# A change to a kernel

A Trainium2 kernel in raw Bass. Each change is traced through the code before it is run; then its result is given, and at the end why.

## The inputs

From the reference program:

~~~python
kernel_name = 'mk_hybrid_d1_jaxref_r8_97f304'
~~~

The reference program's inputs, by name, type and shape:

~~~text
L0_attn_a_x: float32 [4, 1024, 128]
L0_attn_a_Wqkv: float32 [128, 384]
L0_attn_a_Wo: float32 [128, 128]
L0_attn_a_bo: float32 [128]
L0_attn_b_Wq: float32 [128, 1024]
L0_attn_b_Wk: float32 [128, 1024]
L0_attn_b_Wv: float32 [128, 1024]
L0_attn_b_Wo: float32 [1024, 128]
L0_attn_b_bo: float32 [128]
L0_attn_b_rel_pos_bias: float32 [16, 128]
L0_ffn_w_gate: int32 [384, 128]
L0_ffn_w_up: int32 [384, 128]
L0_ffn_w_down: int32 [128, 384]
~~~

## The kernel

This version passes the check below. Parts that the changes do not touch are left out, as marked.

~~~python
import numpy as np
import concourse.bass as bass
from concourse import mybir
from concourse.alu_op_type import AluOpType as ALU
from contextlib import ExitStack
F32 = mybir.dt.float32
BF16 = mybir.dt.bfloat16
I32 = mybir.dt.int32
ACT = mybir.ActivationFunctionType
AX = mybir.AxisListType
ds = bass.ds
P = 128
B, T, D = 4, 1024, 128
NT = B * T // P
CH = 512
NC = B * T // CH
TPC = CH // P
NQ = T // P
HEADS = 16
HD_A = D // HEADS
HD_B = 64
HID = 384
NH = HID // P
EPS = 1e-5
W_SCALE = float(np.float32(1.0 / 127.0))
LOW = -3.0e38
RANGE = 128
LROW = 3 * RANGE
G4 = 4
UNITS = B * HEADS // G4
NPROD = 9
ROW_M = NPROD * HD_A
ROWS = 96
VW = HD_A + 1
VU = NQ * G4 * VW
PAIRS = HEADS // 2
ITERS = B * PAIRS
def tok_tiles(x):
    return x.rearrange("b (n p) d -> p (b n) d", p=P)
def rope_tables():
    half = HD_A // 2
    inv = (np.float32(1.0) / np.power(np.float32(10000.0), np.arange(half, dtype=np.float32) / np.float32(half))).astype(np.float32)
    ang = (np.arange(T, dtype=np.float32)[:, None] * inv[None, :]).astype(np.float32)
    both = np.stack([np.cos(ang.astype(np.float64)), np.sin(ang.astype(np.float64))])
    return np.ascontiguousarray(np.repeat(both, 2, axis=-1).transpose(0, 2, 1)).astype(np.float32)
# ... lines 46 to 59 stand in the diff
        lrow = sb("bias_rows", [HEADS, LROW])
        stat = sb("stat", [P, TPC, 6])
        mv = sb("mean_var", [P, TPC, 2])
# ... lines 63 to 75 stand in the diff
        lrow_ready, lrow_stored = sem("lrow_ready"), sem("lrow_stored")
        stats_done, aggr_done, var_ready, rstd_ready = sem("stats_done"), sem("aggr_done"), sem("var_ready"), sem("rstd_ready")
        xn_ready, xn_T, xnT_ready = sem("xn_ready"), sem("xn_T"), sem("xnT_ready")
        qk_mm, v_mm, v_stored = sem("qk_mm"), sem("v_mm"), sem("v_stored")
        rope_read, q_ready, p1_ready, rest_ready, p2_ready, split_done = (
            sem("rope_read"), sem("q_ready"), sem("p1_ready"), sem("rest_ready"), sem("p2_ready"), sem("split_done"))
# ... lines 82 to 95 stand in the diff
                sp.dma_start(relrow[:, :], rel).then_inc(rel_loaded, 16)
# ... lines 97 to 158 stand in the diff
                        dst = vb[:, u * VU:u * VU + TPC * G4 * VW].rearrange("p (t j w) -> p t j w", t=TPC, j=G4)[:, :, :, 0:HD_A]
# ... lines 160 to 178 stand in the diff
                    wait_alone(dve, stats_done, n + 1, g.seen_dve)
                    for t in range(TPC):
                        ins = dve.bn_aggr(mv[:, t, :], stat[:, t, :])
                    ins.then_inc(aggr_done, 1)
                    dve.wait_ge(aggr_done, n + 1)
# ... lines 184 to 247 stand in the diff
          ([(5, 4, 1, 0), (7, 4, 3, 1)], [(0, 1, 1, 2, 5), (1, 1, 3, 2, 7)])]
BEFORE += [([(qt, 0, TPC, 0)], [(0, 1, TPC, 1, qt)]) for qt in range(TPC, NQ)]
FIRST_PASS = DIAGONALS + BEFORE
KINDS = 3
SECOND_PASS = [(qc, kt, max(0, kt * P - qc * CH)) for qc in range(T // CH) for kt in range((qc + 1) * TPC)]
STEPS = len(SECOND_PASS)
DIAG_STEPS = [s for s, (qc, kt, _) in enumerate(SECOND_PASS) if kt >= qc * TPC]
TILES = G4 * len(FIRST_PASS)
# ... lines 256 to 268 left out
PLACES = interleave()
EARLY = PLACES[-1][1]
def rope_attention(nc, g):
# ... lines 272 to 278 stand in the diff
        m_all = sb("row_max_joined", [P, G4 * NQ])
        mneg = sb("neg_max_parts", [P, 3, G4 * NQ], BF16)
        mrest = sb("max_rest", [P, G4 * NQ])
        mrow = sb("max_rows", [3 * G4 * NQ, P], BF16)
# ... lines 283 to 291 stand in the diff
        mx_set, diag_zeroed = sem("mx_set"), sem("diag_zeroed")
        v_unit, s2_done, exp_done, pv_done = sem("v_unit"), sem("s2_done"), sem("exp_done"), sem("pv_done")
        o_cleared, o_out, o_T, o_in, o_rden, o_norm = (
            sem("o_cleared"), sem("o_out"), sem("o_T"), sem("o_in"), sem("o_rden"), sem("o_norm"))
        bank = lambda n, k=1: g.ps[:, n * CH:(n + k) * CH]
# ... lines 297 to 301 left out
        def q_side(i):
            return stack[i][:, 0, :, :]
        def k_side(i):
            return stack[i][:, 1, :, :]
# ... lines 306 to 328 stand in the diff
                def half(u, i, ahead):
# ... lines 330 to 336 stand in the diff
                    for k in range(3):
                        half(v * 3 + (k + 1), (k + 1) % 3, True)
                half(UNITS - 3, (UNITS - 3) % 3, True)
                half(UNITS - 2, (UNITS - 2) % 3, True)
                for i in range(3):
# ... lines 342 to 349 stand in the diff
                        for x in range(2):
                            wait_alone(pool, exp_done, u * (2 * STEPS) + (2 * s + x + 1), g.seen_pool)
                            block_ = pt[s % 3][:, 2 * x:2 * x + 2, off:off + P]
                            pool.affine_select(out=block_, in_=block_, compare_op=ALU.is_ge, fill=0.0, base=0,
                                               pattern=[[0, 2], [1, P]], channel_multiplier=-1).then_inc(diag_zeroed, 1)
# ... lines 355 to 358 left out
                def normalise(u, n, qc):
                    wait_alone(pool, o_rden, n + 1, g.seen_pool)
                    first = (u // 4) * (NQ * D) + (u % 4) * (G4 * HD_A) + qc * (TPC * D)
                    out = g.O[:, ds(first, TPC * D)].rearrange("p (t c) -> p t c", t=TPC)[:, :, 0:G4 * HD_A]
                    pool.tensor_tensor(out.rearrange("p t (j d) -> p t j d", j=G4), o_raw[:, :, :, 0:HD_A],
                                       rden[:, :, :].unsqueeze(3).broadcast_to([P, TPC, G4, HD_A]), ALU.mult).then_inc(o_norm, 1)
# ... lines 365 to 369 left out
            def _(act):
                def values(u, i):
                    act.wait_ge(pv_done, STEPS * (u - 2) if not isinstance(u, int) else max(0, STEPS * (u - 2)))
                    act.copy(vu[i][:, :, :, :].rearrange("p t j w -> p (t j w)"), g.V[:, ds(u * VU, VU)]).then_inc(v_unit, 1)
                def o_back(n):
# ... lines 375 to 377 left out
                    act.copy(o_raw[:, :, :, :], psX.rearrange("p (t j w) -> p t j w", t=TPC, j=G4)[:, :, :, 0:VW]).then_inc(o_in, 1)
                def o_evac(n, pv):
# ... lines 380 to 382 left out
                    act.copy(oT[:, :], psO).then_inc(o_out, 1)
                def half(u, i, first, ahead):
                    if ahead:
                        values(u + 1, (i + 1) % 3)
                    for s, (qc, kt, off) in enumerate(SECOND_PASS):
                        for x in range(2):
# ... lines 389 to 391 left out
                            act.activation(pt[s % 3][:, 2 * x:2 * x + 2, off:CH], psS[x][:, :, off:CH], ACT.Exp,
                                           scale=float(HD_A) ** -0.5).then_inc(exp_done, 1)
# ... lines 394 to 403 left out
                def max_row(u):
                    act.wait_ge(m_T, u + 1)
                    act.wait_ge(m_loaded, 16 * u)
                    act.copy(mrow[:, :], psX[0:3 * G4 * NQ, 0:P // 2].bitcast(BF16)).then_inc(m_row, 1)
                act.copy(vu[0][:, :, :, :].rearrange("p t j w -> p (t j w)"), g.V[:, 0:VU]).then_inc(v_unit, 1)
# ... lines 409 to 419 left out
            def _(dve):
                def banks(u, lo, hi):
                    for n in range(lo, hi):
                        h, (_, reductions) = n // len(FIRST_PASS), FIRST_PASS[n % len(FIRST_PASS)]
                        dve.wait_ge(p1_done, u * TILES + (n + 1))
                        for col, tiles, w, kind, qt in reductions:
                            src = ps1[n % 2][:, col * P:(col + tiles * w) * P].rearrange("p (t k) -> p t k", t=tiles)
                            ins = dve.reduce_max(mx[:, kind, h, qt:qt + tiles], src, AX.X)
                        ins.then_inc(p1_max, 1)
                def split_max(u):
                    dve.wait_ge(p1_max, TILES * (u + 1))
                    dve.reduce_max(m_all[:, :], mx[:, :, :, :].rearrange("p k h q -> p (h q) k"), AX.X).then_inc(joined, 1)
# ... lines 432 to 435 left out
                    dve.tensor_scalar(mneg[:, 0, :], m, -1.0, None, ALU.mult).then_inc(mneg1, 1)
                    dve.wait_ge(mneg1, u + 1)
                    dve.scalar_tensor_tensor(mrest[:, :], m, -1.0, mneg[:, 0, :], ALU.mult, ALU.subtract).then_inc(mrest1, 1)
# ... lines 439 to 441 left out
                    dve.tensor_tensor(mneg[:, 2, :], mrest[:, :], mneg[:, 1, :], ALU.subtract).then_inc(mneg3, 1)
# ... lines 443 to 457 left out
                dve.memset(mx[:, :, :, :], LOW).then_inc(mx_set, 1)
# ... lines 459 to 472 left out
            def _(pe):
                def loaded(i, n):
                    pe.wait_ge(st_loaded[i], n * (16 * 19))
# ... lines 476 to 518 left out
                def max_transposed(u):
# ... lines 520 to 522 left out
                    pe.transpose(psX[0:3 * G4 * NQ, 0:P // 2].bitcast(BF16), mneg[:, :, :].rearrange("p s n -> p (s n)"), g.identb[:, :]).then_inc(m_T, 1)
                def half(u, i, first, ahead=True, after=True, filled=0):
                    pe.wait_ge(m_loaded, 16 * (u + 1))
                    for s in range(STEPS):
                        for slot in range(SLOTS_1):
                            if slot < 2:
                                scores2(u, i, s, slot, first)
                            elif s > 0:
                                weighted(u, i, s - 1, first)
                            elif not first:
# ... lines 533 to 535 left out
                            elif after and s >= LATER:
# ... lines 537 to 539 left out
                        if s == 1 and not first:
                            o_transposed(u * 2 - 1, lambda: pe.wait_ge(m_row, u + 1))
                        if s == TPC + 1:
# ... lines 543 to 550 stand in the diff
                scores1(0, 0, 0, TILES)
                max_transposed(0)
                loaded(1, 1)
                scores1(1, 1, 0, EARLY)
                half(0, 0, True, filled=1)
                with pe.Fori(0, (UNITS - 4) // 3) as v:
                    for k in range(3):
                        half(v * 3 + (k + 1), (k + 1) % 3, False, filled=v + ((k + 3) // 3 + 1))
                half(UNITS - 3, (UNITS - 3) % 3, False, filled=(UNITS - 1) // 3 + 1)
                half(UNITS - 2, (UNITS - 2) % 3, False, True, False)
                half(UNITS - 1, (UNITS - 1) % 3, False, False, False)
                weighted(UNITS - 1, (UNITS - 1) % 3, STEPS - 1, False)
                o_transposed(2 * UNITS - 1, lambda: pe.wait_ge(o_in, 2 * UNITS - 1))
def ffn(nc, g, second, out):
    with ExitStack() as c:
        tag = "2" if second else "1"
        sb = lambda name, shape, dt=F32: c.enter_context(nc.sbuf_tensor(name + tag, shape, dt))
        sem = lambda name: g.ctx.enter_context(nc.semaphore(name + tag))
# ... lines 569 to 582 left out
        xnT = sb("f_xnT", [P, CH])
# ... lines 584 to 587 left out
        att_loaded, att_T, attT_ready, added_mm, xb_ready = (
            sem("att_loaded"), sem("att_T"), sem("attT_ready"), sem("added_mm"), sem("xb_ready"))
        xc_ready, stats_done, aggr_done, var_ready, rstd_ready, xn_ready = (
            sem("xc_ready"), sem("f_stats"), sem("f_aggr"), sem("f_var"), sem("f_rstd"), sem("f_xn"))
        xn_T, xnT_ready, gate_mm, up_mm, silu_done, h_ready = (
            sem("f_xn_T"), sem("f_xnT"), sem("gate_mm"), sem("up_mm"), sem("silu_done"), sem("h_ready"))
        y_mm, y_ready, y_T, x2_ready, x_kept = sem("y_mm"), sem("y_ready"), sem("y_T"), sem("x2_ready"), sem("x_kept")
        stats2_done, aggr2_done, var2_ready, rstd2_ready, xe_ready, xe_T, xeT_ready = (
            sem("e_stats"), sem("e_aggr"), sem("e_var"), sem("e_rstd"), sem("e_xn"), sem("e_T"), sem("e_xnT"))
        bank = lambda n: g.ps[:, n * CH:(n + 1) * CH]
        psG, psU = [bank(0), bank(1)], [bank(2), bank(3)]
        psY, psF, psA, psT = bank(4), bank(5), bank(6), bank(7)
# ... lines 600 to 602 left out
        def run(eng, front, body):
            front(0, 0)
            body(0, 0, True, True)
            with eng.Fori(0, (NC - 2) // 2) as v:
                for k in range(2):
                    body(v * 2 + (k + 1), (k + 1) % 2, False, True)
            body(NC - 1, (NC - 1) % 2, False, False)
        with nc.Block() as block:
            @block.sync
            def _(sp):
                def load(n):
                    sp.wait_ge(att_T, n)
                    src = g.yT if second else g.O
                    sp.dma_start(att[:, :], src[:, ds(n * CH, CH)]).then_inc(att_loaded, 16)
                def keep(n):
                    sp.wait_ge(x2_ready, n + 1)
                    if second:
                        dst = tok_tiles(out)[:, ds(n * TPC, TPC), :]
                        sp.dma_start(dst, x2[:, :, :]).then_inc(x_kept, 16)
                    else:
                        sp.dma_start(g.X[:, ds(n * TPC, TPC), :], x2[:, :, :]).then_inc(x_kept, 16)
# ... lines 624 to 628 left out
                sp.wait_ge(x_kept, 16 * NC)
            @block.gpsimd
            def _(pool):
                def front(n, i):
                    pool.wait_ge(xc_ready, n)
                    pool.tensor_tensor(xb[:, :, :], g.X[:, ds(n * TPC, TPC), :],
                                       bias[:, :].unsqueeze(1).broadcast_to([P, TPC, P]), ALU.add).then_inc(xb_ready, 1)
                    pool.wait_ge(var_ready, n + 1)
                    pool.tensor_tensor(rstd[:, :], ve[:, :], g.expo[:, :], ALU.pow).then_inc(rstd_ready, 1)
                def body(n, i, first, ahead):
                    if ahead:
                        front(n + 1, 1 - i)
                    if not second:
                        pool.wait_ge(var2_ready, n + 1)
                        pool.tensor_tensor(rstd2[:, :], ve2[:, :], g.expo[:, :], ALU.pow).then_inc(rstd2_ready, 1)
                run(pool, front, body)
            @block.scalar
            def _(act):
# ... lines 647 to 660 left out
                def body(n, i, first, ahead):
                    for j in range(NH):
                        act.wait_ge(gate_mm, n * NH + (j + 1))
                        if not (first and j < 2):
                            act.wait_ge(h_ready, n * NH + (j - 1 if j else 0))
                        act.activation(gate[:, j % 2, :], psG[j % 2], ACT.Silu).then_inc(silu_done, 1)
                    if ahead:
                        front_a(n + 1)
                    if not second and not first:
                        tail(n - 1)
                    act.wait_ge(y_mm, n + 1)
                    act.copy(y[:, :], psY).then_inc(y_ready, 1)
                    if ahead:
                        front_b(n + 1)
# ... lines 675 to 678 left out
            def _(dve):
                def stats(n, x, st, m, v, s1, s2, s3):
                    for t in range(TPC):
                        ins = dve.bn_stats(st[:, t, :], x[:, t, :])
                    ins.then_inc(s1, 1)
                    wait_alone(dve, s1, n + 1, g.seen_dve)
                    for t in range(TPC):
                        ins = dve.bn_aggr(m[:, t, :], st[:, t, :])
                    ins.then_inc(s2, 1)
                    dve.wait_ge(s2, n + 1)
                    dve.tensor_scalar_add(v[:, :], m[:, :, 1], EPS).then_inc(s3, 1)
                def norm(dst, x, m, r, done):
                    for t in range(TPC):
                        ins = dve.tensor_scalar(dst[:, t, :], x[:, t, :], m[:, t, 0:1], r[:, t:t + 1], ALU.subtract, ALU.mult)
                    ins.then_inc(done, 1)
# ... lines 694 to 710 left out
                def body(n, i, first, ahead):
# ... lines 712 to 735 left out
            def _(pe):
                def front_a(n, first):
                    pe.wait_ge(att_loaded, 16 * (n + 1))
                    dst = psA if second else psF
# ... lines 740 to 769 left out
                def body(n, i, first, ahead):
# ... lines 771 to 808 left out
def bias_attention(nc, g, wq, wk, wv, wo):
    with ExitStack() as c:
        sb = lambda name, shape, dt=F32: c.enter_context(nc.sbuf_tensor(name, shape, dt))
        sem = lambda name: g.ctx.enter_context(nc.semaphore(name))
        w3 = sb("w_pair", [P, 3, P])
        wo_p = sb("wo_pair", [P, P])
        nat = sb("pair_parts", [P, 6, T], BF16)
        rest = sb("pair_rest", [P, 2, CH])
        stack = [sb(f"pair_stack{i}", [P, 2, 5, T], BF16) for i in range(2)]
# ... lines 818 to 827 left out
        w_loaded, wo_loaded = sem("b_w_loaded"), sem("b_wo_loaded")
        st_loaded = [sem(f"b_st_loaded{i}") for i in range(2)]
# ... lines 830 to 832 left out
        p1_ready, rest_ready, p2_ready, p3_ready, vT_ready = (
# ... lines 834 to 839 left out
        psT = [g.ps[:, 2 * T:2 * T + CH], g.ps[:, 2 * T + CH:3 * T]]
# ... lines 841 to 850 left out
        def run(eng, body):
            body(0, 0, True, True)
            with eng.Fori(0, (ITERS - 2) // 2) as n:
                for k in range(2):
                    body(n * 2 + (k + 1), (k + 1) % 2, False, True)
            body(ITERS - 1, (ITERS - 1) % 2, False, False)
        with nc.Block() as block:
            @block.sync
            def _(sp):
# ... lines 860 to 869 left out
                def gather(par, q_side):
                    for h in range(2):
                        rows = slice(HD_B * h, HD_B * (h + 1))
# ... lines 873 to 877 left out
                        for dst, part, n in copies:
                            src = nat[rows, part, :] if n == 1 else nat[rows, part:part + n, :]
# ... lines 880 to 886 left out
                def body(i, par, first, ahead):
                    if not ahead:
                        return
                    if not first:
                        sp.wait_ge(max_done, i * TILES2)
                        sp.wait_ge(s_done, i * TILES2)
                    load_band(i + 1, 1 - par)
                    next_pair(i + 1, 1 - par, jobs_before(i))
                    load_w(i + 2)
                    if not first:
                        sp.wait_ge(job_mm, jobs_before(i) + JOBS + 2)
                        load_wo(i)
# ... lines 899 to 912 left out
            def _(pool):
                def third(i, k):
                    pool.wait_ge(p2_ready, i * 4 + (k + 1))
                    x, half = k // 2, k % 2
                    pool.tensor_tensor(nat[:, 3 * x + 2, half * CH:(half + 1) * CH], rest[:, half, :],
                                       nat[:, 3 * x + 1, half * CH:(half + 1) * CH], ALU.subtract).then_inc(p3_ready, 1)
# ... lines 919 to 924 left out
                def body(i, par, first, ahead):
                    for t in range(NQ):
                        if t + 1 < NQ or ahead:
                            divide(i * TILES2 + 2 * (t + 1), t + 1)
                        if ahead and t < 2:
                            third(i + 1, 2 * t)
                            third(i + 1, 2 * t + 1)
# ... lines 932 to 938 left out
            def _(act):
# ... lines 940 to 970 left out
                def body(i, par, first, ahead):
                    base = jobs_before(i)
                    for t in range(NQ):
                        ks = (2 * t, 2 * t + 1) if ahead and t < 3 else (None, None)
                        if ks[0] is not None:
                            job_out(i + 1, ks[0], base)
                        evac(i, t, 0)
                        if t + 2 < NQ or ahead:
                            exponent(i * TILES2 + 2 * (t + 2), t + 2, 0)
                        if ks[1] is not None:
                            job_out(i + 1, ks[1], base)
                        evac(i, t, 1)
                        if t + 2 < NQ or ahead:
                            exponent(i * TILES2 + (2 * (t + 2) + 1), t + 2, 1)
# ... lines 985 to 991 left out
            def _(dve):
# ... lines 993 to 1035 left out
                def body(i, par, first, ahead):
                    base = jobs_before(i)
# ... lines 1038 to 1077 left out
            def _(pe):
# ... lines 1079 to 1108 left out
                def transposed(i, t, h, first):
                    pe.wait_ge(norm_done, i * TILES2 + (2 * t + h + 1))
                    for q in range(GROUPS[t]):
                        n = GROUPS_BEFORE[t] + h * GROUPS[t] + q
                        if not (first and n < 2):
                            pe.wait_ge(t_out[n % 2], i * (NG // 2) + n // 2)
                        for b in range(q * GROUP, min(ORDER[t] + 1, (q + 1) * GROUP)):
                            ins = pe.transpose(psT[n % 2][:, (b % GROUP) * P:(b % GROUP + 1) * P], sc[:, t % SLOTS, h, b * P:(b + 1) * P], g.identf[:, :])
                        ins.then_inc(t_done, 1)
# ... lines 1118 to 1129 left out
                def body(i, par, first, ahead):
                    base = jobs_before(i)
                    for t in range(NQ):
                        if ahead and t + 2 == NQ:
                            pe.wait_ge(st_loaded[1 - par], stacks(i + 1))
# ... lines 1135 to 1152 left out
                pe.wait_ge(st_loaded[0], 12 * 16)
# ... lines 1154 to 1160 left out
def build(nc, x, wqkv, wo_a, bo_a, wq, wk, wv, wo_b, bo_b, rel, w_gate, w_up, w_down, out):
    with ExitStack() as ctx:
        class g:
            pass
        g.ctx = ctx
        g.seen_dve = ctx.enter_context(nc.semaphore("seen_dve"))
        g.seen_pool = ctx.enter_context(nc.semaphore("seen_pool"))
        g.consts = ctx.enter_context(nc.semaphore("consts"))
        sb = lambda name, shape, dt=F32: ctx.enter_context(nc.sbuf_tensor(name, shape, dt))
        g.ps = ctx.enter_context(nc.psum_tensor("ps", [P, 8 * CH], F32))
        g.X = sb("x_stream", [P, NT, P])
        g.identf = sb("identf", [P, P])
        g.identb = sb("identb", [P, P], BF16)
        g.expo = sb("minus_half", [P, TPC])
        g.wgT = sb("w_gateT", [P, HID])
        g.wuT = sb("w_upT", [P, HID])
        g.wdT = sb("w_downT", [P, HID])
# ... lines 1178 to 1183 stand in the diff
        g.lrep_flat = lrep
        tables = nc.inline_tensor(rope_tables(), "rope_tables").ap()
        g.yT = sb("att_bT", [P, B * T])
        with ExitStack() as c1:
            g.xnT = c1.enter_context(nc.sbuf_tensor("x_normT", [P, B * T], F32))
            with ExitStack() as c2:
                g.O = c2.enter_context(nc.sbuf_tensor("att_a", [P, NT * D + D - G4 * HD_A], F32))
                with ExitStack() as c3:
                    sb = lambda name, shape, dt=F32: c3.enter_context(nc.sbuf_tensor(name, shape, dt))
# ... lines 1193 to 1198 stand in the diff
            bias_attention(nc, g, wq, wk, wv, wo_b)
        ffn(nc, g, True, out)
_NAMES = ["L0_attn_a_x", "L0_attn_a_Wqkv", "L0_attn_a_Wo", "L0_attn_a_bo", "L0_attn_b_Wq", "L0_attn_b_Wk", "L0_attn_b_Wv",
          "L0_attn_b_Wo", "L0_attn_b_bo", "L0_attn_b_rel_pos_bias", "L0_ffn_w_gate", "L0_ffn_w_up", "L0_ffn_w_down"]
def kernel(**inputs):
# ... lines 1204 to 1211 left out
    out = nc.dram_tensor("out", (B, T, D), F32, kind="ExternalOutput").ap()
# ... lines 1213 to 1215 left out
~~~

## The check

Each version is built for the chip and then run in the instruction-level simulator with its race detector on. The run must end, and the outputs must be finite and agree with the reference within bounds. A version can fail by a data race, a semaphore race, a deadlock, NaN or inf, wrong values, a read of memory that it has not written, or a refusal by the build. The simulator fills memory that was never written with NaN and refuses most reads of bytes that still belong to an earlier tile.

## Change 1, to the kernel above

~~~diff
--- before.py
+++ after.py
@@ -46,14 +46,26 @@
 def wait_alone(eng, sem, value, seen):
     eng.wait_ge(sem, value)
     eng.sem_inc(seen, 1)
+def load_stack(sp, g, u, i):
+    rows = (u // 4) * T
+    for qp in range(3):
+        src = g.qs[qp, 0, ds((u % 4) * (G4 * HD_A), G4 * HD_A), ds(rows, T)].rearrange("(h d) t -> d h t", d=HD_A)
+        for kp in range(3):
+            r = (qp * 3 + kp) * HD_A
+            sp.dma_start(g.stack[i][r:r + HD_A, 0, :, :], src).then_inc(g.st_loaded[i], 16)
+    for kp in range(3):
+        src = g.qs[kp, 1, ds((u % 4) * (G4 * HD_A), G4 * HD_A), ds(rows, T)].rearrange("(h d) t -> d h t", d=HD_A)
+        for qp in range(3):
+            r = (qp * 3 + kp) * HD_A
+            sp.dma_start(g.stack[i][r:r + HD_A, 1, :, :], src).then_inc(g.st_loaded[i], 16)
+    sp.dma_start(g.stack[i][ROW_M:ROW_M + 3, 0, :, :], g.zero_one[:, 0, :, :]).then_inc(g.st_loaded[i], 16)
 def prepare(nc, g, x, wqkv, rel, w_gate, w_up, w_down, wo_a, bo_a, bo_b, tables):
     with ExitStack() as c:
         sb = lambda name, shape, dt=F32: c.enter_context(nc.sbuf_tensor(name, shape, dt))
         sem = lambda name: g.ctx.enter_context(nc.semaphore(name))
         w3 = sb("w_qkv", [P, 3, P])
         wrot = sb("w_rot", [P, 2, P])
-        cos = sb("cos", [P, T])
-        sin = sb("sin", [P, T])
+        cos, sin = g.O[:, 0:T], g.O[:, T:2 * T]
         wi = sb("w_int", [P, 3, HID], I32)
         wf = sb("w_float", [P, 3, HID])
         relrow = sb("rel_rows", [HEADS, RANGE])
@@ -63,13 +75,14 @@
         ve = sb("var_eps", [P, TPC])
         rstd = sb("rstd", [P, TPC])
         xn = sb("xn", [P, TPC, P])
-        xnT = sb("xnT", [P, CH])
+        xnT = [sb(f"xnT{i}", [P, CH]) for i in range(2)]
         tc = sb("times_cos", [P, 2, CH])
         tsn = sb("times_sin", [P, 2, CH])
         qk = sb("qk_roped", [P, 2, CH])
         rest = sb("qk_rest", [P, 2, CH])
-        parts = sb("qk_parts", [P, 3, 2, CH], BF16)
-        x_loaded, w_loaded, tab_loaded = sem("x_loaded"), sem("w_loaded"), sem("tab_loaded")
+        parts = [sb(f"qk_parts{i}", [P, 3, 2, CH], BF16) for i in range(2)]
+        x_loaded = [sem(f"x_loaded{i}") for i in range(3)]
+        w_loaded, tab_loaded = sem("w_loaded"), sem("tab_loaded")
         int_loaded, rel_loaded, later_loaded = sem("int_loaded"), sem("rel_loaded"), sem("later_loaded")
         zeroed, consts, ones_set = sem("zeroed"), g.consts, sem("ones_set")
         rot_ready, wf_ready, ffn_T, ffn_stored = sem("rot_ready"), sem("wf_ready"), sem("ffn_T"), sem("ffn_stored")
@@ -82,14 +95,28 @@
         parts_stored = sem("parts_stored")
         psT = g.ps[:, 0:CH]
         psV = g.ps[:, CH:2 * CH]
-        psM = g.ps[:, 2 * CH:4 * CH]
-        psR = g.ps[:, 4 * CH:6 * CH]
+        psQ = [g.ps[:, (2 + j) * CH:(3 + j) * CH] for j in range(4)]
         psW = g.ps[:, 6 * CH:8 * CH]
+        def run(eng, body, between=lambda n: None):
+            for n in range(2):
+                body(n, n % 2)
+                between(n)
+            with eng.Fori(0, (NC - 4) // 2) as m:
+                for k in range(2):
+                    body(m * 2 + (k + 2), k % 2)
+            body(NC - 2, 0)
+            body(NC - 1, 1)
+        def known(n, least):
+            return isinstance(n, int) and n < least
+        def is_last(n):
+            return isinstance(n, int) and n == NC - 1
         with nc.Block() as block:
             @block.sync
             def _(sp):
-                for b in range(B):
-                    sp.dma_start(g.X[:, b * NQ:(b + 1) * NQ, :], tok_tiles(x)[:, b * NQ:(b + 1) * NQ, :]).then_inc(x_loaded, 16)
+                for n in range(2):
+                    sp.dma_start(g.X[:, n * TPC:(n + 1) * TPC, :], tok_tiles(x)[:, n * TPC:(n + 1) * TPC, :]).then_inc(x_loaded[n], 16)
+                for b in range(1, B):
+                    sp.dma_start(g.X[:, b * NQ:(b + 1) * NQ, :], tok_tiles(x)[:, b * NQ:(b + 1) * NQ, :]).then_inc(x_loaded[2], 16)
                 for n, w in enumerate((w_gate, w_up)):
                     sp.dma_start(wi[:, n, :].rearrange("p (t d) -> p t d", t=NH), w.rearrange("(t p) d -> p t d", p=P)).then_inc(int_loaded, 16)
                 sp.dma_start(wi[:, 2, :], w_down).then_inc(int_loaded, 16)
@@ -97,62 +124,87 @@
                 sp.dma_start(g.wo_a[:, :], wo_a).then_inc(later_loaded, 16)
                 for dst, src in ((g.bo_a, bo_a), (g.bo_b, bo_b)):
                     sp.dma_start(dst[:, :], bass.AP(src.tensor, src.offset, [[0, P], [1, P]])).then_inc(later_loaded, 16)
-                sp.wait_ge(lrow_ready, 3)
-                sp.dma_start(g.lrep, lrow[:, :].unsqueeze(1).broadcast_to([HEADS, P, LROW])).then_inc(lrow_stored, 16)
-                with sp.Fori(0, NC) as n:
+                def store(n, par):
                     sp.wait_ge(split_done, n + 1)
                     sp.dma_start(g.qs.rearrange("s k p t -> p (s k) t")[:, :, ds(n * CH, CH)],
-                                 parts[:, :, :, :].rearrange("p s k t -> p (s k) t")).then_inc(parts_stored, 16)
+                                 parts[par][:, :, :, :].rearrange("p s k t -> p (s k) t")).then_inc(parts_stored, 16)
+                def between(n):
+                    if n == 0:
+                        sp.wait_ge(lrow_ready, 3)
+                        sp.dma_start(g.lrep, lrow[:, :].unsqueeze(1).broadcast_to([HEADS, P, LROW])).then_inc(lrow_stored, 16)
+                    else:
+                        sp.wait_ge(parts_stored, 16 * T // CH)
+                        sp.wait_ge(g.st_zeroed, 3)
+                        sp.wait_ge(g.zero_one_set, 2)
+                        for i in range(3):
+                            sp.dma_start(g.stack[i][ROW_M:ROW_M + 3, 1, :, :], g.zero_one[:, 1, :, :]).then_inc(g.ones_in, 16)
+                        load_stack(sp, g, 0, 0)
+                run(sp, store, between)
                 sp.wait_ge(parts_stored, 16 * NC)
                 sp.wait_ge(lrow_stored, 16)
                 sp.wait_ge(later_loaded, 48)
             @block.gpsimd
             def _(pool):
                 pool.memset(g.identf[:, :], 0.0).then_inc(zeroed, 1)
-                pool.memset(g.identb[:, :], 0.0).then_inc(zeroed, 1)
                 pool.memset(g.expo[:, :], -0.5).then_inc(zeroed, 1)
-                pool.wait_ge(zeroed, 3)
-                for m in (g.identf, g.identb):
-                    pool.affine_select(out=m[:, :], in_=m[:, :], compare_op=ALU.not_equal, fill=1.0, base=0,
-                                       pattern=[[-1, P]], channel_multiplier=1).then_inc(consts, 1)
-                pool.memset(g.maskq[:, :], 0.0).then_inc(zeroed, 1)
-                pool.memset(g.zero_one[:, 0, :, :], 0.0).then_inc(zeroed, 1)
-                pool.memset(g.zero_one[:, 1, :, :], 1.0).then_inc(zeroed, 1)
-                pool.memset(g.V[:, :], 1.0).then_inc(ones_set, 1)
-                pool.wait_ge(zeroed, 6)
-                pool.affine_select(out=g.maskq[:, :], in_=g.maskq[:, :], compare_op=ALU.is_ge, fill=LOW, base=0,
-                                   pattern=[[0, TPC], [-1, P]], channel_multiplier=1).then_inc(consts, 1)
+                pool.wait_ge(zeroed, 2)
+                pool.affine_select(out=g.identf[:, :], in_=g.identf[:, :], compare_op=ALU.not_equal, fill=1.0, base=0,
+                                   pattern=[[-1, P]], channel_multiplier=1).then_inc(consts, 1)
                 def rstd_of(n):
                     pool.wait_ge(var_ready, n + 1)
                     pool.tensor_tensor(rstd[:, :], ve[:, :], g.expo[:, :], ALU.pow).then_inc(rstd_ready, 1)
                 def rope_sum(n):
-                    pool.wait_ge(rope_read, n + 1)
-                    pool.wait_ge(split_done, n)
-                    pool.tensor_tensor(qk[:, :, :], tc[:, :, :], tsn[:, :, :], ALU.add).then_inc(q_ready, 1)
+                    for k in range(2):
+                        pool.wait_ge(rope_read, n * 4 + (2 * k + 2))
+                        if not known(n, 1):
+                            pool.wait_ge(rest_ready, n)
+                        pool.tensor_tensor(qk[:, k, :], tc[:, k, :], tsn[:, k, :], ALU.add).then_inc(q_ready, 1)
+                def third(n, par):
+                    pool.wait_ge(p2_ready, n + 1)
+                    pool.tensor_tensor(parts[par][:, 2, :, :], rest[:, :, :], parts[par][:, 1, :, :], ALU.subtract).then_inc(split_done, 1)
+                def body(n, par):
+                    if not is_last(n):
+                        rstd_of(n + 1)
+                    if not known(n, 1):
+                        third(n - 1, 1 - par)
+                    rope_sum(n)
                 rstd_of(0)
-                with pool.Fori(0, NC - 1) as n:
-                    rstd_of(n + 1)
-                    rope_sum(n)
-                rope_sum(NC - 1)
+                pool.memset(g.V[:, :], 1.0).then_inc(ones_set, 1)
+                def between(n):
+                    if n == 1:
+                        return
+                    pool.memset(g.identb[:, :], 0.0).then_inc(zeroed, 1)
+                    pool.memset(g.maskq[:, :], 0.0).then_inc(zeroed, 1)
+                    pool.wait_ge(zeroed, 4)
+                    pool.affine_select(out=g.identb[:, :], in_=g.identb[:, :], compare_op=ALU.not_equal, fill=1.0, base=0,
+                                       pattern=[[-1, P]], channel_multiplier=1).then_inc(consts, 1)
+                    pool.affine_select(out=g.maskq[:, :], in_=g.maskq[:, :], compare_op=ALU.is_ge, fill=LOW, base=0,
+                                       pattern=[[0, TPC], [-1, P]], channel_multiplier=1).then_inc(consts, 1)
+                    pool.wait_ge(consts, 3)
+                    for k in range(2):
+                        pool.memset(g.zero_one[:, k, :, :], float(k)).then_inc(g.zero_one_set, 1)
+                    pool.wait_ge(g.zero_one_set, 2)
+                    for i in range(3):
+                        pool.memset(g.stack[i][64:ROWS, :, :, :].rearrange("p a h t -> p (a h t)").bitcast(F32), 0.0).then_inc(g.st_zeroed, 1)
+                    pool.wait_ge(g.st_zeroed, 3)
+                run(pool, body, between)
+                third(NC - 1, 1)
             @block.scalar
             def _(act):
                 act.dma_start(w3[:, :, :].rearrange("p k m -> p (k m)"), wqkv).then_inc(w_loaded, 16)
                 for dst, k in ((cos, 0), (sin, 1)):
-                    for h in range(HEADS):
-                        act.dma_start(dst[h * HD_A:(h + 1) * HD_A, :], tables[k, :, :]).then_inc(tab_loaded, 16)
+                    act.dma_start(dst, tables[k, :, :].unsqueeze(0).broadcast_to([HEADS, HD_A, T])).then_inc(tab_loaded, 16)
                 act.wait_ge(w_loaded, 16)
                 pairs = w3[:, 0:2, :].rearrange("p k (m two) -> p k m two", two=2)
                 rot = wrot[:, :, :].rearrange("p k (m two) -> p k m two", two=2)
                 act.mul(rot[:, :, :, 0], pairs[:, :, :, 1], -1.0)
                 act.copy(rot[:, :, :, 1], pairs[:, :, :, 0]).then_inc(rot_ready, 1)
-                for n, dst in enumerate((g.wgT, g.wuT, g.wdT)):
-                    act.wait_ge(ffn_T, n + 1)
-                    act.copy(dst[:, :], psW[:, (n % 2) * CH:(n % 2) * CH + HID]).then_inc(ffn_stored, 1)
-                act.wait_ge(ones_set, 1)
-                with act.Fori(0, NC) as n:
+                def normal_T(n, par):
                     act.wait_ge(xn_T, n + 1)
-                    act.wait_ge(v_mm, n)
-                    act.copy(xnT[:, :], psT).then_inc(xnT_ready, 1)
+                    if not known(n, 2):
+                        act.wait_ge(v_mm, n - 1)
+                    act.copy(xnT[par][:, :], psT).then_inc(xnT_ready, 1)
+                def values(n):
                     act.wait_ge(v_mm, n + 1)
                     vb = g.V[:, ds((n // 2) * (4 * VU) + (n % 2) * (TPC * G4 * VW), 3 * VU + TPC * G4 * VW)]
                     for u in range(4):
@@ -160,19 +212,38 @@
                         src = psV.rearrange("p (t u j d) -> p t u j d", t=TPC, u=4, j=G4)[:, :, u, :, :]
                         ins = act.copy(dst, src)
                     ins.then_inc(v_stored, 1)
-                    act.wait_ge(q_ready, n + 1)
-                    act.wait_ge(parts_stored, 16 * n)
-                    act.copy(parts[:, 0, :, :], qk[:, :, :]).then_inc(p1_ready, 1)
+                def first(n, par, k):
+                    act.wait_ge(q_ready, n * 2 + (k + 1))
+                    if not known(n, 2):
+                        act.wait_ge(parts_stored, (n - 1) * 16)
+                    act.copy(parts[par][:, 0, k, :], qk[:, k, :]).then_inc(p1_ready, 1)
+                def second(n, par):
+                    act.wait_ge(rest_ready, n + 1)
+                    act.copy(parts[par][:, 1, :, :], rest[:, :, :]).then_inc(p2_ready, 1)
+                def body(n, par):
+                    if not known(n, 1):
+                        second(n - 1, 1 - par)
+                    values(n)
+                    first(n, par, 0)
+                    if not is_last(n):
+                        normal_T(n + 1, 1 - par)
+                    first(n, par, 1)
+                def between(n):
+                    for k, dst in enumerate((g.wgT, g.wuT, g.wdT)):
+                        if (k == 2) == (n == 1):
+                            act.wait_ge(ffn_T, k + 1)
+                            act.copy(dst[:, :], psW[:, (k % 2) * CH:(k % 2) * CH + HID]).then_inc(ffn_stored, 1)
+                normal_T(0, 0)
+                act.wait_ge(ones_set, 1)
+                run(act, body, between)
+                second(NC - 1, 1)
             @block.vector
             def _(dve):
-                dve.wait_ge(int_loaded, 48)
-                dve.tensor_scalar(wf[:, :, :], wi[:, :, :], W_SCALE, None, ALU.mult).then_inc(wf_ready, 1)
-                dve.wait_ge(rel_loaded, 16)
-                dve.memset(lrow[:, 0:RANGE], 0.0).then_inc(lrow_ready, 1)
-                dve.tensor_scalar(lrow[:, RANGE:2 * RANGE], relrow[:, :], relrow[:, 0:1], None, ALU.subtract).then_inc(lrow_ready, 1)
-                dve.memset(lrow[:, 2 * RANGE:LROW], LOW).then_inc(lrow_ready, 1)
-                dve.wait_ge(x_loaded, 64)
                 def stats(n):
+                    if known(n, 2):
+                        dve.wait_ge(x_loaded[n], 16)
+                    elif isinstance(n, int) and n == 2:
+                        dve.wait_ge(x_loaded[2], 16 * (B - 1))
                     for t in range(TPC):
                         ins = dve.bn_stats(stat[:, t, :], g.X[:, ds(n * TPC + t, 1), :].rearrange("p a d -> p (a d)"))
                     ins.then_inc(stats_done, 1)
@@ -184,64 +255,86 @@
                     dve.tensor_scalar_add(ve[:, :], mv[:, :, 1], EPS).then_inc(var_ready, 1)
                 def norm(n):
                     dve.wait_ge(rstd_ready, n + 1)
-                    dve.wait_ge(xn_T, n)
+                    if not known(n, 1):
+                        dve.wait_ge(xn_T, n)
                     for t in range(TPC):
                         ins = dve.tensor_scalar(xn[:, t, :], g.X[:, ds(n * TPC + t, 1), :].rearrange("p a d -> p (a d)"),
                                                 mv[:, t, 0:1], rstd[:, t:t + 1], ALU.subtract, ALU.mult)
                     ins.then_inc(xn_ready, 1)
                 def rope(n):
-                    dve.wait_ge(qk_mm, n + 1)
-                    dve.wait_ge(q_ready, n)
-                    for k in range(2):
-                        dve.tensor_tensor(tc[:, k, :], psM[:, k * CH:(k + 1) * CH], cos[:, ds((n % 2) * CH, CH)], ALU.mult)
-                    for k in range(2):
-                        ins = dve.tensor_tensor(tsn[:, k, :], psR[:, k * CH:(k + 1) * CH], sin[:, ds((n % 2) * CH, CH)], ALU.mult)
-                    ins.then_inc(rope_read, 1)
-                def split(n):
-                    dve.wait_ge(p1_ready, n + 1)
-                    dve.tensor_tensor(rest[:, :, :], qk[:, :, :], parts[:, 0, :, :], ALU.subtract).then_inc(rest_ready, 1)
-                    dve.wait_ge(rest_ready, n + 1)
-                    dve.tensor_copy(parts[:, 1, :, :], rest[:, :, :]).then_inc(p2_ready, 1)
-                    dve.wait_ge(p2_ready, n + 1)
-                    dve.tensor_tensor(parts[:, 2, :, :], rest[:, :, :], parts[:, 1, :, :], ALU.subtract).then_inc(split_done, 1)
+                    for j in range(4):
+                        dve.wait_ge(qk_mm, n * 4 + (j + 1))
+                        if not known(n, 1):
+                            dve.wait_ge(q_ready, n * 2 + (j // 2 - 1))
+                        dst, table = ((tc, cos), (tsn, sin))[j % 2]
+                        dve.tensor_tensor(dst[:, j // 2, :], psQ[j], table[:, ds((n % 2) * CH, CH)], ALU.mult).then_inc(rope_read, 1)
+                def split(n, par):
+                    dve.wait_ge(p1_ready, n * 2 + 2)
+                    if not known(n, 1):
+                        dve.wait_ge(split_done, n)
+                    dve.tensor_tensor(rest[:, :, :], qk[:, :, :], parts[par][:, 0, :, :], ALU.subtract).then_inc(rest_ready, 1)
+                def body(n, par):
+                    if not is_last(n):
+                        stats(n + 1)
+                    if not known(n, 1):
+                        split(n - 1, 1 - par)
+                    rope(n)
+                    if not is_last(n):
+                        norm(n + 1)
+                def between(n):
+                    if n == 1:
+                        return
+                    dve.wait_ge(rel_loaded, 16)
+                    dve.memset(lrow[:, 0:RANGE], 0.0).then_inc(lrow_ready, 1)
+                    dve.tensor_scalar(lrow[:, RANGE:2 * RANGE], relrow[:, :], relrow[:, 0:1], None, ALU.subtract).then_inc(lrow_ready, 1)
+                    dve.memset(lrow[:, 2 * RANGE:LROW], LOW).then_inc(lrow_ready, 1)
                 stats(0)
                 norm(0)
-                dve.wait_ge(tab_loaded, 2 * 16 * HEADS)
-                with dve.Fori(0, NC - 1) as n:
-                    stats(n + 1)
-                    rope(n)
-                    norm(n + 1)
-                    split(n)
-                rope(NC - 1)
-                split(NC - 1)
+                dve.wait_ge(int_loaded, 48)
+                dve.tensor_scalar(wf[:, :, :], wi[:, :, :], W_SCALE, None, ALU.mult).then_inc(wf_ready, 1)
+                dve.wait_ge(tab_loaded, 32)
+                run(dve, body, between)
+                split(NC - 1, 1)
             @block.tensor
             def _(pe):
-                pe.wait_ge(consts, 2)
-                pe.wait_ge(wf_ready, 1)
-                for n in range(3):
-                    if n == 2:
-                        pe.wait_ge(ffn_stored, 1)
-                    for t in range(NH):
-                        ins = pe.transpose(psW[:, (n % 2) * CH + t * P:(n % 2) * CH + (t + 1) * P], wf[:, n, t * P:(t + 1) * P], g.identf[:, :])
-                    ins.then_inc(ffn_T, 1)
-                pe.wait_ge(rot_ready, 1)
-                with pe.Fori(0, NC) as n:
+                def transposed(n):
                     pe.wait_ge(xn_ready, n + 1)
-                    pe.wait_ge(xnT_ready, n)
+                    if not known(n, 1):
+                        pe.wait_ge(xnT_ready, n)
                     for t in range(TPC):
                         ins = pe.transpose(psT[:, t * P:(t + 1) * P], xn[:, t, :], g.identf[:, :])
                     ins.then_inc(xn_T, 1)
+                def rotary(n, par):
                     pe.wait_ge(xnT_ready, n + 1)
-                    pe.wait_ge(rope_read, n)
-                    for k in range(2):
-                        pe.matmul(psM[:, k * CH:(k + 1) * CH], w3[:, k, :], xnT[:, :], start=True, stop=True)
-                    for k in range(2):
-                        ins = pe.matmul(psR[:, k * CH:(k + 1) * CH], wrot[:, k, :], xnT[:, :], start=True, stop=True)
-                    ins.then_inc(qk_mm, 1)
-                    pe.wait_ge(v_stored, n)
-                    for t in range(TPC):
-                        ins = pe.matmul(psV[:, t * P:(t + 1) * P], xnT[:, t * P:(t + 1) * P], w3[:, 2, :], start=True, stop=True)
+                    for j in range(4):
+                        if not known(n, 1):
+                            pe.wait_ge(rope_read, n * 4 + (j - 3))
+                        w = (w3, wrot)[j % 2]
+                        pe.matmul(psQ[j], w[:, j // 2, :], xnT[par][:, :], start=True, stop=True).then_inc(qk_mm, 1)
+                def values(n, par):
+                    if not known(n, 1):
+                        pe.wait_ge(v_stored, n)
+                    for t in range(TPC):
+                        ins = pe.matmul(psV[:, t * P:(t + 1) * P], xnT[par][:, t * P:(t + 1) * P], w3[:, 2, :], start=True, stop=True)
                     ins.then_inc(v_mm, 1)
+                def body(n, par):
+                    rotary(n, par)
+                    values(n, par)
+                    if not is_last(n):
+                        transposed(n + 1)
+                def between(n):
+                    for k in range(3):
+                        if (k == 2) == (n == 1):
+                            if k == 2:
+                                pe.wait_ge(ffn_stored, 1)
+                            for t in range(NH):
+                                ins = pe.transpose(psW[:, (k % 2) * CH + t * P:(k % 2) * CH + (t + 1) * P], wf[:, k, t * P:(t + 1) * P], g.identf[:, :])
+                            ins.then_inc(ffn_T, 1)
+                pe.wait_ge(consts, 1)
+                transposed(0)
+                pe.wait_ge(rot_ready, 1)
+                pe.wait_ge(wf_ready, 1)
+                run(pe, body, between)
 DIAGONALS = [([(qt, qt, 1, qt % TPC) for qt in range(lo, lo + TPC)], [(0, TPC, 1, 0, lo)]) for lo in (0, TPC)]
 BEFORE = [([(1, 0, 1, 0), (3, 0, 3, 1)], [(0, 1, 1, 1, 1), (1, 1, 3, 1, 3)]),
           ([(2, 0, 2, 0), (6, 4, 2, 2)], [(0, 1, 2, 1, 2), (2, 1, 2, 2, 6)]),
@@ -272,7 +365,7 @@
     with ExitStack() as c:
         sb = lambda name, shape, dt=F32: c.enter_context(nc.sbuf_tensor(name, shape, dt))
         sem = lambda name: g.ctx.enter_context(nc.semaphore(name))
-        stack = [sb(f"stack{i}", [ROWS, 2, G4, T], BF16) for i in range(3)]
+        stack = g.stack
         vu = [sb(f"v_unit{i}", [P, NQ, G4, VW]) for i in range(3)]
         pt = [sb(f"probs{i}", [P, G4, CH]) for i in range(3)]
         mx = sb("row_max", [P, KINDS, G4, NQ])
@@ -283,9 +376,7 @@
         oT = sb("oT", [P, CH])
         o_raw = sb("o_raw", [P, TPC, G4, VW])
         rden = sb("rden", [P, TPC, G4])
-        st_zeroed = sem("st_zeroed")
-        ones_in = sem("ones_in")
-        st_loaded = [sem(f"st_loaded{i}") for i in range(3)]
+        st_loaded = g.st_loaded
         p1_done, p1_max = sem("p1_done"), sem("p1_max")
         joined, mneg1, mrest1, mneg2, mneg3, m_T, m_row, m_loaded = (
             sem("max_joined"), sem("mneg1"), sem("mrest1"), sem("mneg2"), sem("mneg3"), sem("m_T"), sem("m_row"), sem("m_loaded"))
@@ -306,23 +397,8 @@
         with nc.Block() as block:
             @block.sync
             def _(sp):
-                def load(u, i):
-                    rows = (u // 4) * T
-                    for qp in range(3):
-                        src = g.qs[qp, 0, ds((u % 4) * (G4 * HD_A), G4 * HD_A), ds(rows, T)].rearrange("(h d) t -> d h t", d=HD_A)
-                        for kp in range(3):
-                            r = (qp * 3 + kp) * HD_A
-                            sp.dma_start(stack[i][r:r + HD_A, 0, :, :], src).then_inc(st_loaded[i], 16)
-                    for kp in range(3):
-                        src = g.qs[kp, 1, ds((u % 4) * (G4 * HD_A), G4 * HD_A), ds(rows, T)].rearrange("(h d) t -> d h t", d=HD_A)
-                        for qp in range(3):
-                            r = (qp * 3 + kp) * HD_A
-                            sp.dma_start(stack[i][r:r + HD_A, 1, :, :], src).then_inc(st_loaded[i], 16)
-                    sp.dma_start(q_side(i)[ROW_M:ROW_M + 3, :, :], g.zero_one[:, 0, :, :]).then_inc(st_loaded[i], 16)
-                sp.wait_ge(st_zeroed, 3)
-                for i in range(3):
-                    sp.dma_start(k_side(i)[ROW_M:ROW_M + 3, :, :], g.zero_one[:, 1, :, :]).then_inc(ones_in, 16)
-                    load(i, i)
+                for i in range(1, 3):
+                    load_stack(sp, g, i, i)
                 def max_rows(u, i):
                     sp.wait_ge(m_row, u + 1)
                     sp.dma_start(q_side(i)[ROW_M:ROW_M + 3, :, :], mrow[:, :]).then_inc(m_loaded, 16)
@@ -330,7 +406,7 @@
                     if ahead:
                         max_rows(u + 1, (i + 1) % 3)
                     sp.wait_ge(s2_done, 2 * STEPS * (u + 1))
-                    load((u + 3) % UNITS, i)
+                    load_stack(sp, g, (u + 3) % UNITS, i)
                 max_rows(0, 0)
                 half(0, 0, True)
                 with sp.Fori(0, (UNITS - 4) // 3) as v:
@@ -342,8 +418,6 @@
                     sp.wait_ge(st_loaded[i], 16 * 19 * len([u for u in range(UNITS + 2) if u % 3 == i]))
             @block.gpsimd
             def _(pool):
-                for i in range(3):
-                    pool.memset(stack[i][64:ROWS, :, :, :].rearrange("p a h t -> p (a h t)").bitcast(F32), 0.0).then_inc(st_zeroed, 1)
                 def zero_above(u, first):
                     for n, s in enumerate(DIAG_STEPS):
                         off = SECOND_PASS[s][2]
@@ -543,8 +617,8 @@
                             o_transposed(u * 2, (lambda: pe.wait_ge(m_row, u + 1)) if first else (lambda: pe.wait_ge(o_in, u * 2)))
                         if ahead and s == MAX_T:
                             max_transposed(u + 1)
-                pe.wait_ge(ones_in, 48)
-                pe.wait_ge(st_zeroed, 3)
+                pe.wait_ge(g.ones_in, 48)
+                pe.wait_ge(g.st_zeroed, 3)
                 pe.wait_ge(o_cleared, 1)
                 pe.wait_ge(g.consts, 3)
                 loaded(0, 1)
@@ -1178,6 +1252,10 @@
         g.wo_a = sb("wo_a", [P, P])
         g.bo_a = sb("bo_a", [P, P])
         g.bo_b = sb("bo_b", [P, P])
+        g.st_zeroed = ctx.enter_context(nc.semaphore("st_zeroed"))
+        g.zero_one_set = ctx.enter_context(nc.semaphore("zero_one_set"))
+        g.ones_in = ctx.enter_context(nc.semaphore("ones_in"))
+        g.st_loaded = [ctx.enter_context(nc.semaphore(f"st_loaded{i}")) for i in range(3)]
         g.qs = nc.dram_tensor("qk_parts_dram", (3, 2, P, B * T), BF16, kind="Internal").ap()
         lrep = nc.dram_tensor("bias_rows_dram", (HEADS * P * LROW + P,), F32, kind="Internal").ap()
         g.lrep = lrep[0:HEADS * P * LROW].rearrange("(h q n) -> h q n", h=HEADS, q=P)
@@ -1193,6 +1271,7 @@
                     g.maskq = sb("mask_query_key", [P, CH], BF16)
                     g.zero_one = sb("zero_one", [3, 2, G4, T], BF16)
                     g.V = sb("values_a", [P, UNITS * VU])
+                    g.stack = [sb(f"stack{i}", [ROWS, 2, G4, T], BF16) for i in range(3)]
                     prepare(nc, g, x, wqkv, rel, w_gate, w_up, w_down, wo_a, bo_a, bo_b, tables)
                     rope_attention(nc, g)
                 ffn(nc, g, False, out)
~~~

### Trace

**Step 1. The hunks in order.**
- Top: adds `load_stack` (19 DMAs on `g.st_loaded[i]`); `cos` and `sin` become columns 0:1024 and 1024:2048 of `g.O`.
- Buffers: `xnT` and `parts` become pairs; `x_loaded` becomes three semaphores.
- PSUM: `psQ` is banks 2 to 5; `run`, `known` and `is_last` are new.
- Sync: split loads of x, `store(n, par)`, and `between` with the bias store, ones rows and unit 0's stack load.
- Pool: constants reordered, `rope_sum` per half, `third` added, stack zeroing moved in.
- Scalar: two broadcast table DMAs; `normal_T`, `values`, `first`, `second`.
- Vector: per-bank `rope`, one-instruction `split`. Tensor: `transposed`, `rotary`, `values`.
- rope_attention: stack, zeroing and first load removed; semaphores move to `g`.
- build: four semaphore names and `g.stack` added.

**Step 2. Space.** During prepare the outer bytes per partition are X 16384, identities 768, expo 32, FFN weights 4608, three small rows 1536, yT 16384, xnT 16384, O 16768, maskq 1024, zero_one 16384, V 18432, stacks 49152: 157856. Prepare itself adds 48832 (w3 1536, wrot 1024, wi and wf 9216, relrow 512, lrow 1536, small 192, xn 2048, xnT 4096, tc/tsn/qk/rest 16384, parts 12288). The total is 206688 against the about 208 KiB that the Trainium skill's SBUF page leaves usable. It fits.

**Step 3. Trips and x.** `run` gives n = 0, 1, then m = 0, 1 gives 2 to 5, then 6, 7; parity equals n % 2 throughout. `stats(0)` and `stats(1)` wait on their own semaphores for 16. `stats(2)`, called from body(1) with an integer, waits `x_loaded[2]` at 48, the total of three DMAs. Later trips are covered.

**Step 4. Tables.** Destination is [128, 1024], source [16, 8, 1024]: equal element counts. Mismatched views already occur in `dma_start(q_side(i)[ROW_M:ROW_M + 3, :, :], mrow[:, :])`, [3,4,1024] against [96,128]. Two DMAs give 32, and `dve.wait_ge(tab_loaded, 32)` asks for all of it. Does anything overwrite O early? No printed prepare line writes O beyond these tables, and every table read precedes the end of prepare's block.

**Step 5. PE to Vector.** `rotary(n)` waits `rope_read` 4n+j-3, which is the count after rope(n-1) read bank j: for n = 1, 2, 3, 4, 5 at bank indices giving 4+j-3 = j+1, exact. `psQ` banks are separate, so Vector reading bank 2 beside PE writing bank 3 is no collision. `rope(n)` waits `q_ready` 2n-1 for half 0 and 2n for half 1, exactly the earlier `rope_sum` reads.

**Step 6. xnT pair.** `normal_T(n)` for n >= 2 waits `v_mm` n-1, so values(n-2) finished with that buffer; rotary(n-2) lies earlier on PE, whose matmuls complete in order. psT is protected by `xnT_ready` n and psV by `v_stored` n.

**Step 7. qk and rest.** `rope_sum(n)` waits `rest_ready` n, after split(n-1) read qk; that split waited `p1_ready` 2n, covering the scalar reads. `split(n)` waits `split_done` n, so third(n-1), and through `p2_ready` second(n-1), have read rest. Last trip: split(7), second(7,1), third(7,1) all name buffer 1.

**Step 8. Is there a cycle?** In body(n-1) Scalar puts `normal_T(n)` between the two `first` calls. It needs transposed(n), hence norm(n), hence rope(n-1), which needs only rope_sum(n-2), and rstd_of(n), which opens the pool body. Then third(n-1) needs second(n-1), split(n-1), both firsts of n-1 and rope_sum(n-1), all earlier. Sync's `between(0)` waits on Vector's `between(0)`; `between(1)` waits on Pool's zeroing, done after pool body(0). No loop of waits appears.

**Step 9. Constants and FFN weights.** identf is ready at consts 1; expo sits behind `zeroed` 2. identb and maskq finish at consts 3, and rope_attention still waits for 3. PE writes bank 6 again only after `ffn_stored` 1, the copy of k = 0. `wf_ready` precedes all those transposes.

**Step 10. Stack.** Sync waits `st_zeroed` 3 and `zero_one_set` 2 before the ones rows and `load_stack`, and `parts_stored` 32 before reading chunks 0 and 1 of qs. Unit 0 reads only tokens 0 to 1023. Later stores write other columns. Loads 1 and 2 come after `sp.wait_ge(parts_stored, 16 * NC)`. PE's `loaded(0, 1)` asks 304, all 19 increments.

**Step 11. The parts pair and its store semaphore.** The writer is `act.wait_ge(parts_stored, (n - 1) * 16)` then `act.copy(parts[par][:, 0, k, :], ...)`. The reader is the DMA in `store(n, par)`, which waits only for `split_done` n+1 and increments the single `parts_stored` by 16. Question: does a count of 16(n-1) show that store(n-2) has landed?

Old code had one buffer, so the next store's source could not be written until all 16n had arrived, and just one store was in flight. Now take n = 2. Sync issues store(0), waits for `lrow_ready`, issues the bias DMA, then waits `split_done` 2 and issues store(1). Nothing there waits for store(0). `split_done` 2 comes from third(1) in pool body(2), before `rope_sum(2)`; scalar's first(2) waits `q_ready` 5, so store(1) can already be running when it tests `parts_stored >= 16`.

The Trainium skill's DMA page says a DMA's 16 counts come from engines finishing independently, that completion is not FIFO per issuing engine, and that two DMAs in flight on one semaphore can fill each other's count. Thus 15 counts of store(0) and one of store(1) meet the wait while one engine still reads `parts[0]`.

Could another wait close it? At n = 3, yes: sync's `between(1)` waits 32 before store(2). At n = 4, store(2) and store(3) follow back to back, and the wait for 48 can again be met by a mixture. third(n-1) implies only that first(n-1) saw 16(n-2), which does not cover store(n-2). It stays open, at n = 2 and at n = 4 to 7.

**Step 12. Weighing.** Arithmetic, banks, space and wait chains hold. The one open place is `parts_stored`: double buffering allowed two stores in flight on one semaphore, with a wait for the first alone. The same gap would let the copy overwrite bytes still being read, but the ambiguous wait is met first. How finely the simulator separates the increments of two DMAs on one queue is unknown, and if it completes them whole and in order the version passes. The forecast is a semaphore race on `parts_stored`.

Verdict before the run: it fails with a semaphore race (chance of passing: 36 in 100).

### Result

The version failed with a semaphore race.

~~~text
SemaphoreRace: Activation (I-338) waits for semaphore $141 parts_stored >= 16, which can be met by SP (I-65) (incremented it to 16) and also by SP (I-69) (incremented it to 32): on hardware the wait may pass after either.
~~~

## Trying a fix

Step 11 found this: Activation (I-338) is the wait in `first(2, 0, k)`; SP (I-65) and SP (I-69) are `store(0, 0)` and `store(1, 1)`. Each store must be issued only after the previous one lands, while both `parts` buffers stay.

~~~diff
--- before.py
+++ after.py
@@ -127,4 +127,6 @@
                 def store(n, par):
                     sp.wait_ge(split_done, n + 1)
+                    if not known(n, 1):
+                        sp.wait_ge(parts_stored, n * 16)
                     sp.dma_start(g.qs.rearrange("s k p t -> p (s k) t")[:, :, ds(n * CH, CH)],
                                  parts[par][:, :, :, :].rearrange("p s k t -> p (s k) t")).then_inc(parts_stored, 16)
~~~

Before `store(n, par)` the count must be 16n, so all its increments come after those that Scalar's wait for 16(n-1) counts. No wait cycle appears: earlier stores need nothing later. The waits for 32 and 128 stay exact, and no semaphore or byte is added. Scalar can still fill one buffer while the other is stored. The remaining risk is a second fault hidden behind this one, in the stack load or the table views. Chance of passing: 84 in 100.

The patched version passed the check.

The run confirms the added wait; the patched version was not run on a chip. It cures the fault and adds more order than needed: `store(n, par)` waits at `n * 16`, so two stores no longer overlap, though both `parts` buffers remain. The cause's "must be issued only after the previous one lands" is too strong, since a semaphore for each buffer would also tell the stores apart. No second fault showed.

## Why change 1 failed

The deciding rule is in the message and in the Trainium skill's DMA page: in-flight DMAs sharing a semaphore can fill each other's count. By that rule a chip could overwrite `parts[0]` while it is still being read; not run. The unchanged kernel waited `16 * n` with one buffer, so the next store could be issued only after that wait.

The trace in hindsight. The forecast was right. Step 11 decided it, with the same wait, value 16 and pair of stores as the message. The result did not turn on step 12's doubt about "How finely the simulator separates the increments": the message lists each increment whole, to 16 and to 32, and still reports both as able to meet the wait, so step 12's "if it completes them whole and in order the version passes" is not borne out.

Step 5 is false at "for n = 1, 2, 3, 4, 5 at bank indices giving 4+j-3 = j+1": only n = 1 gives j+1, and n = 2 gives j+5. The general 4n+j-3 it states is right.

Step 8 is false at "which needs only rope_sum(n-2)": `rope(n-1)` also waits `qk_mm` and follows `split(n-2)`, which waits `p1_ready` 2n-2. Those producers are earlier too, so no cycle results.

The space total 206688 and the n = 3 exception recount correctly.

To carry over. When a single buffer stored by DMA becomes two, check whether the next store can be issued before the wait for the previous one. If it can and both add to one semaphore, an intermediate count no longer identifies which store landed.
